# A change to a kernel

A Trainium2 kernel in raw Bass. Each change is traced through the code before it is run; then its result is given, and at the end why.

## The inputs

From the reference program:

~~~python
kernel_name = 'mk_gnn_preln_d1_gnn_r8_2f9736'
~~~

The reference program's inputs, by name, type and shape:

~~~text
x: float32 [6250, 160]
src: int32 [206250]
dst: int32 [206250]
edge_attr_10: float32 [206250, 10]
edge_attr_4: float32 [206250, 4]
node_vec1: float32 [6250, 1]
L0_gnn_W_si0: float32 [64, 64]
L0_gnn_W_si1: float32 [32, 32]
L0_gnn_W_l1_0: float32 [64, 64]
L0_gnn_W_l1_1: float32 [32, 32]
L0_gnn_W_l2_00: float32 [64, 64]
L0_gnn_W_l2_10: float32 [32, 64]
L0_gnn_W_l2_01: float32 [64, 32]
L0_gnn_W_l2_11: float32 [32, 32]
L0_gnn_W_fc1: float32 [10, 100]
L0_gnn_W_fc2: float32 [100, 192]
~~~

## The kernel

This version passes the check below. Parts that the changes do not touch are left out, as marked.

~~~python
import numpy as np
import concourse.bass as bass
from concourse import mybir
from contextlib import ExitStack
P = 128
N = 6250
E = 206250
MUL0, MUL1 = 64, 32
C = MUL0 + 3 * MUL1
N_BASIS, N_RADIAL = 10, 100
NW = 2 * MUL0 + 2 * MUL1
BLOCKS = -(-N // P)
CHUNK = 7
CHUNKS = BLOCKS // CHUNK
assert CHUNKS % 2
STORES = CHUNKS + 1
Z = MUL0 + 2 * MUL1
assert Z == P
UNITS = [(0, 2), (2, 4), (4, 6), (6, CHUNK)]
NU = len(UNITS)
assert NU % 2 == 0
assert CHUNKS * CHUNK == BLOCKS
NP = BLOCKS * P
T = 4
W = 32
V = 5
G = 4
HALF = 2
TURNS = -(-E // (P * T * G))
GROUPS = TURNS * G
TILES = GROUPS * T
EDGE_GROUPS = -(-E // (P * T))
LEFT = EDGE_GROUPS - (TURNS - 1) * G
PAIRS = TURNS // 2
assert TURNS == 2 * PAIRS + 1
LAG = 3
IN_LOOP = PAIRS - LAG
assert IN_LOOP == BLOCKS - 2 and 2 <= LEFT
FIN = 6 * W
EP = TILES * P
GE = T * P
NA = N + W
M = 2 * P
TRASH = NP
ND = NP + P
EPS = 1e-5
K_RADIAL = float(np.sqrt(2.0) / np.sqrt(N_BASIS))
K_SUM = float(0.5 / np.sqrt(16.0) / np.sqrt(MUL0 + MUL1) / np.sqrt(N_RADIAL))
K_DOT = float(1.0 / np.sqrt(3.0))
F32 = mybir.dt.float32
I32 = mybir.dt.int32
ALU = mybir.AluOpType
ACT = mybir.ActivationFunctionType
AX = mybir.AxisListType
def gnn_layer(nc, x, src, dst, radial, attr, avec, w_lin, w_lin_z, w_self, w_self_z, w_last, wf1, wf2, out):
    ctx = ExitStack()
    with ctx:
        def sb(name, shape, dt=F32):
            return ctx.enter_context(nc.sbuf_tensor(name, shape, dt))
        def sem(name):
            return ctx.enter_context(nc.semaphore(name))
        table = nc.dram_tensor("table", (NP, C), F32).ap()
        sums_d = nc.dram_tensor("sums_d", (ND, 4 * P), F32).ap()
        acc = sb("acc", [P, 4, NA])
        xres = sb("xres", [P, BLOCKS, C])
        a_sb = sb("a_sb", [P, BLOCKS])
        dst_i = sb("dst_i", [P, TILES], I32)
        dst_rel = sb("dst_rel", [P, TILES])
        base_f = sb("base_f", [1, GROUPS])
        base_i = sb("base_i", [1, GROUPS], I32)
        iota_i = sb("iota_i", [P, W], I32)
        iota_w = sb("iota_w", [P, W])
# ... lines 73 to 82 left out
        w_out = sb("w_out", [P, 4, C])
        stats = sb("stats", [P, CHUNK, 6])
        mean_var = sb("mean_var", [P, CHUNK, 2])
        eps = sb("eps", [P, 1])
        std = sb("std", [P, CHUNK])
        early = sb("early", [P, 1])
        rstd = sb("rstd", [P, BLOCKS])
        shift = sb("shift", [P, BLOCKS])
        hid = sb("hid", [P, CHUNK, C])
        hid_t = sb("hid_t", [P, 2, 2, 2 * P])
        idx = sb("idx", [P, 2, HALF * T], I32)
# ... lines 94 to 101 left out
        fin_in = sb("fin_in", [P, 4, P])
        l_st = y[:, :, :, :].rearrange("p g t c -> p (g t c)")[:, 0:2 * CHUNK * C].rearrange("p (n b c) -> p n b c", n=2, b=CHUNK)
        least = acc[:, 0, 0:TILES].bitcast(I32)
        above = msg[:, :, :, :].rearrange("p s t m -> p (s t m)")[:, 0:TILES].bitcast(I32)
        spare = msg[:, 1, :, :].rearrange("p t m -> p (t m)")
        full, sums = spare[:, 0:4 * P], spare[:, 4 * P:8 * P]
        spare = hot[:, 1, :, :, :].rearrange("p t v w -> p (t v w)")
        same, same_before, dst_bc = (spare[:, n * P:(n + 1) * P] for n in range(3))
        lower = sb("lower", [P, P])
        dst_col = sb("dst_col", [P, 1])
        repeats = sb("repeats", [P, 1])
        trash_i = sb("trash_i", [P, 1], I32)
        trash = sb("trash", [P, 1])
        away = sb("away", [P, 1])
        idx_sum = sb("idx_sum", [P, 1], I32)
        rows_in = y[:, 0, :, :].rearrange("p t c -> p (t c)")[:, 0:4 * P]
        def ps(name, shape):
            return ctx.enter_context(nc.psum_tensor(name, shape, F32))
        ps_h = ps("ps_h", [P, 2, 512])
        ps_w = ps("ps_w", [P, 2, T, 256])
        ps_s = ps("ps_s", [P, 2, 512])
        sp_passed, dve_passed, pool_passed = sem("sp_passed"), sem("dve_passed"), sem("pool_passed")
        ld_x = sem("ld_x")
        ld_dst = sem("ld_dst")
        ld_a = sem("ld_a")
        ld_w = sem("ld_w")
        ld_wnode = sem("ld_wnode")
        zeroed = sem("zeroed")
        consts = sem("consts")
        dst_step = sem("dst_step")
        base_bc = sem("base_bc")
        flag_sum = sem("flag_sum")
        flag_set = sem("flag_set")
        order_step = sem("order_step")
        w_scaled = sem("w_scaled")
        w_end_scaled = sem("w_end_scaled")
        bn_done = sem("bn_done")
        aggr_done = sem("aggr_done")
        std_done = sem("std_done")
        rstd_done = sem("rstd_done")
        norm_done = sem("norm_done")
        hid_done = sem("hid_done")
        tr_done = sem("tr_done")
        hidt_done = sem("hidt_done")
# ... lines 146 to 168 left out
        fin_copied = sem("fin_copied")
        fin_mm = sem("fin_mm")
        fin_done = sem("fin_done")
        stored = sem("stored")
        table_v = table.rearrange("(b p) c -> p b c", p=P)
        x_v = x.rearrange("(b p) c -> p b c", p=P)
        out_v = out.rearrange("(b p) c -> p b c", p=P)
        base_ps = ps_w[:, 0, 2:4, :].rearrange("p a c -> p (a c)")
        flag_ps = ps_w[0:1, 1, 3, 0:1]
        def last_products(b):
            return ps_h[:, b - IN_LOOP, 2 * P:2 * P + C]
        def by_path(eng, windowed, general):
            eng.wait_ge(flag_set, 1)
            outside = eng.value_load(flag_i[0:1, 0:1], min_val=0, max_val=3 * P)
            with eng.If(outside):
                general()
            with eng.Else():
                windowed()
        block = ctx.enter_context(nc.Block())
        @block.sync
        def _(sp):
            def load_x(c, first):
                if not first:
                    sp.wait_ge(ld_x, 16 * c)
                    sp.sem_inc(sp_passed, 1)
                at = bass.ds(c * CHUNK, CHUNK)
                sp.dma_start(xres[:, at, :], x_v[:, at, :]).then_inc(ld_x, 16)
            load_x(0, True)
            with sp.Fori(1, CHUNKS) as c:
                load_x(c, False)
            def load_half(i, c, first):
                k = i * 2 + c
                if not first:
                    sp.wait_ge(fc1_done, (k - 1) * HALF)
                    sp.sem_inc(sp_passed, 1)
                sp.dma_start(rad[:, c, :], radial[:, bass.ds(k * HALF * GE, HALF * GE)]).then_inc(ld_rad[c], 16)
                if not first:
                    for j in range(HALF * c, HALF * c + HALF):
                        sp.wait_ge(gathered[j], i * (16 * T))
                    sp.sem_inc(sp_passed, 1)
                sp.dma_start(idx[:, c, :], src[:, bass.ds(k * HALF * T, HALF * T)]).then_inc(ld_idx[c], 16)
                if not first:
                    sp.wait_ge(msg_done, (k - 1) * HALF * 4)
                    sp.sem_inc(sp_passed, 1)
                sp.dma_start(attr_sb[:, c, :, :], attr[:, bass.ds(k * HALF * T, HALF * T), :]).then_inc(ld_attr[c], 16)
            for c in range(2):
                load_half(0, c, True)
            def store_table(c, stores, parity, lo, hi):
                sp.wait_ge(l_done, c * NU + NU)
                sp.sem_inc(sp_passed, 1)
                if stores is not None:
                    sp.wait_ge(table_out, stores * 16)
                sp.dma_start(table_v[:, bass.ds(c * CHUNK + lo, hi - lo), :], l_st[:, parity, lo:hi, :]).then_inc(table_out, 16)
            store_table(0, None, 0, 0, CHUNK)
            store_table(1, 1, 1, 0, CHUNK)
            with sp.Fori(1, CHUNKS // 2) as t:
                for parity in range(2):
                    store_table(t * 2 + parity, t * 2 + parity, parity, 0, CHUNK)
            for units, (lo, hi) in enumerate(UNITS):
                sp.wait_ge(l_done, (CHUNKS - 1) * NU + units + 1)
                sp.sem_inc(sp_passed, 1)
                sp.dma_start(table_v[:, (CHUNKS - 1) * CHUNK + lo:(CHUNKS - 1) * CHUNK + hi, :],
                             l_st[:, (CHUNKS - 1) % 2, lo:hi, :]).then_inc(table_end, 16)
            def store_out(c, lo, hi):
                sp.wait_ge(fin_done, c * CHUNK + hi)
                sp.sem_inc(sp_passed, 1)
                at = bass.ds(c * CHUNK + lo, hi - lo)
                sp.dma_start(out_v[:, at, :], xres[:, at, :]).then_inc(stored, 16)
            def store_rest(begin):
                with sp.Fori(begin, CHUNKS - 1) as c:
                    store_out(c, 0, CHUNK)
                store_out(CHUNKS - 1, 0, CHUNK - 1)
                store_out(CHUNKS - 1, CHUNK - 1, CHUNK)
            def store_block(b):
                sp.wait_ge(fin_done, b + 1)
                sp.sem_inc(sp_passed, 1)
                at = bass.ds(b, 1)
                sp.dma_start(out_v[:, at, :], xres[:, at, :]).then_inc(stored, 16)
            def windowed():
                for c in range(2):
                    load_half(1, c, False)
                def pair(k):
                    for i in (k * 2, k * 2 + 1):
                        for c in range(2):
                            load_half(i, c, False)
                with sp.Fori(1, LAG + 1) as k:
                    pair(k)
                with sp.Fori(LAG + 1, PAIRS) as k:
                    pair(k)
                    store_block(k - (LAG + 1))
# ... lines 259 to 263 left out
            def general():
                for loaded in (ld_rad[0], ld_idx[0], ld_attr[0]):
                    sp.wait_ge(loaded, 16)
                sp.wait_ge(zeroed, 1)
                with sp.Fori(0, ND // P) as b:
                    sp.dma_start(sums_d[bass.ds(b * P, P), :], acc[:, 0, 0:4 * P]).then_inc(g_zeroed, 16)
                with sp.Fori(0, GROUPS) as g:
                    sp.wait_ge(g_free, g + 1)
                    sp.sem_inc(sp_passed, 1)
                    sp.dma_start(rad[:, 0, 0:GE], radial[:, bass.ds(g * GE, GE)]).then_inc(g_loaded, 16)
                    sp.dma_start(idx[:, 0, 0:T], src[:, bass.ds(g * T, T)]).then_inc(g_loaded, 16)
                    sp.dma_start(attr_sb[:, 0, 0:T, :], attr[:, bass.ds(g * T, T), :]).then_inc(g_loaded, 16)
                sp.wait_ge(g_turn, TILES + 1)
                with sp.Fori(0, BLOCKS) as b:
                    sp.wait_ge(g_block_free, b + 1)
                    sp.sem_inc(sp_passed, 1)
                    sp.dma_start(rows_in, sums_d[bass.ds(b * P, P), :]).then_inc(g_block_in, 16)
                store_rest(0)
                sp.wait_ge(stored, 16 * STORES)
            by_path(sp, windowed, general)
        @block.gpsimd
        def _(pool):
# ... lines 286 to 299 left out
            nc.gpsimd.iota(least[:, 0:ramp], pattern=[[P, PAIRS], [0, ramp // PAIRS]], base=-P * (LAG - 1),
                           channel_multiplier=0).then_inc(order_step, 1)
            nc.gpsimd.iota(least[:, ramp:TILES], pattern=[[0, TILES - ramp]], base=P * (IN_LOOP + 1),
                           channel_multiplier=0).then_inc(order_step, 1)
            pool.wait_ge(order_step, 2)
            pool.wait_ge(ld_dst, 16)
            nc.gpsimd.tensor_copy(base_f[:, :], dst_i[0:1, 0:TILES:T]).then_inc(dst_step, 1)
            nc.gpsimd.tensor_copy(dst_rel[:, :], dst_i[:, :]).then_inc(dst_step, 1)
            nc.gpsimd.tensor_tensor(above, dst_i[:, :], least, ALU.subtract).then_inc(order_step, 1)
            pool.wait_ge(ld_w, 80)
            for n, (part, scale) in enumerate(((wself[:, 0:MUL0], MUL0 ** -0.5), (wself[:, MUL0:P], MUL1 ** -0.5),
# ... lines 311 to 316 left out
            def table_stored():
                pool.wait_ge(table_out, 16 * (CHUNKS - 1))
                pool.wait_ge(table_end, 16 * NU)
            def gather_group(i, j, first, landed):
                if j % HALF == 0:
                    pool.wait_ge(ld_idx[j // HALF], i * 16 + 16)
                if not first:
                    pool.wait_ge(msg_done, (i * G + j - G + 1) * 4)
                    pool.sem_inc(pool_passed, 1)
                for t in range(T):
                    col = (j % HALF) * T + t
                    nc.gpsimd.indirect_dma_start(
                        out=y[:, j, t, :], out_offset=None, in_=table,
                        in_offset=bass.IndirectOffsetOnAxis(ap=idx[:, j // HALF, col:col + 1], axis=0),
                    ).then_inc(landed[t], 16)
            def windowed():
                table_stored()
                for j in range(G):
                    gather_group(0, j, True, [gathered[j]] * T)
                with pool.Fori(1, TURNS - 1) as i:
                    for j in range(G):
                        gather_group(i, j, False, [gathered[j]] * T)
                for j in range(LEFT - 1):
                    gather_group(TURNS - 1, j, False, [gathered[j]] * T)
                gather_group(TURNS - 1, LEFT - 1, False, [last_rows[t // 2] for t in range(T)])
            def general():
                table_stored()
                pool.wait_ge(g_zeroed, 16 * (ND // P))
                pool.sem_inc(g_turn, 1)
                with pool.Fori(0, GROUPS) as g:
                    pool.wait_ge(g_loaded, g * 48 + 48)
                    pool.sem_inc(pool_passed, 1)
                    for t in range(T):
                        nc.gpsimd.indirect_dma_start(
                            out=y[:, 0, t, :], out_offset=None, in_=table,
                            in_offset=bass.IndirectOffsetOnAxis(ap=idx[:, 0, t:t + 1], axis=0),
                        ).then_inc(g_rows, 16)
                    for t in range(T):
                        n = g * T + t
                        pool.wait_ge(g_taken, n + 1)
                        pool.sem_inc(pool_passed, 1)
                        nc.gpsimd.indirect_dma_start(
                            out=sums_d, out_offset=bass.IndirectOffsetOnAxis(ap=idx_sum[:, :], axis=0),
                            in_=sums, in_offset=None, compute_op=ALU.add,
                        ).then_inc(g_added, 16)
                        pool.wait_ge(g_added, n * 16 + 16)
                        pool.sem_inc(g_turn, 1)
            by_path(pool, windowed, general)
        @block.scalar
        def _(act):
            act.dma_start(wl[:, :], w_lin).then_inc(ld_wnode, 16)
            act.dma_start(wlz[:, :], w_lin_z).then_inc(ld_wnode, 16)
            act.dma_start(a_sb[:, :], avec).then_inc(ld_a, 16)
            act.dma_start(dst_i[:, :], dst).then_inc(ld_dst, 16)
            act.dma_start(wself[:, :], w_self).then_inc(ld_w, 16)
            act.dma_start(wselfz[:, :], w_self_z).then_inc(ld_w, 16)
            act.dma_start(w_out[:, :, :], w_last).then_inc(ld_w, 16)
            act.dma_start(w_fc1[:, :], wf1).then_inc(ld_w, 16)
            act.dma_start(w_fc2[:, :], wf2).then_inc(ld_w, 16)
            act.wait_ge(consts, 3)
            def deviation(c):
                act.wait_ge(aggr_done, c + 1)
                nc.scalar.activation(std[:, :], mean_var[:, :, 1], ACT.Sqrt, bias=eps[:, :], scale=1.0).then_inc(std_done, 1)
            def normalize(b, n):
                at = bass.ds(b, 1)
                nc.scalar.activation(hid[:, n, :], xres[:, at, :].rearrange("p b c -> p (b c)"), ACT.Relu,
                                     bias=shift[:, at], scale=rstd[:, at]).then_inc(hid_done, 1)
            def chunk(c, last):
                def move(u):
                    lo, hi = UNITS[u]
                    act.wait_ge(tr_done, c * NU + u + 1)
                    nc.scalar.activation(hid_t[:, u % 2, 0:hi - lo, :], ps_h[:, u % 2, 0:(hi - lo) * 2 * P].rearrange("p (b k) -> p b k", k=2 * P),
                                         ACT.Copy).then_inc(hidt_done, 1)
                for u in range(NU):
                    if u < NU - 1:
                        for b in range(*UNITS[u + 1]):
                            normalize(c * CHUNK + b, b)
                    elif not last:
                        act.wait_ge(norm_done, c + 2)
                        for b in range(*UNITS[0]):
                            normalize((c + 1) * CHUNK + b, b)
                    move(u)
                    if u == 1 and not last:
                        deviation(c + 1)
            nc.scalar.activation(early[:, :], eps[:, :], ACT.Sqrt)
            deviation(0)
            act.wait_ge(norm_done, 1)
            for b in range(*UNITS[0]):
                normalize(b, b)
            chunk(0, False)
            with act.Fori(1, CHUNKS - 1) as c:
                chunk(c, False)
            chunk(CHUNKS - 1, True)
            def relu(g, s, first):
                act.wait_ge(fc1_done, g + 1)
                if not first:
                    act.wait_ge(fc2_done, g - 1)
                nc.scalar.activation(hr[:, s, :], ps_h[0:N_RADIAL, s, 0:GE], ACT.Relu, scale=K_RADIAL).then_inc(relu_done, 1)
            def move_block(b, n, bank):
                act.wait_ge(tr_done, b + (CHUNKS * NU + 1))
                nc.scalar.activation(hid_t[:, n, 0, :], ps_h[:, bank, 0:2 * P], ACT.Copy).then_inc(hidt_done, 1)
            def copy_block(b):
                nc.scalar.activation(fin_in[:, :, :], acc[:, :, bass.ds(b * P, P)], ACT.Copy).then_inc(fin_copied, 1)
            def windowed():
                def pair(k, first, finish):
                    for j in range(2 * G):
                        relu(k * (2 * G) + j, j % 2, first and j < 2)
                        if finish and j == 1:
                            normalize(k - LAG, 0)
                        if finish and j == 2:
                            move_block(k - LAG, 0, 1)
                        if finish and j == 3:
                            act.wait_ge(acc_done, k * (8 * G))
                            copy_block(k - LAG)
                pair(0, True, False)
                with act.Fori(1, LAG) as k:
                    pair(k, False, False)
                with act.Fori(LAG, PAIRS) as k:
                    pair(k, False, True)
                for j in range(LEFT):
                    relu((TURNS - 1) * G + j, j % 2, False)
# ... lines 438 to 442 left out
                copy_block(IN_LOOP)
                act.wait_ge(acc_done, 4 * EDGE_GROUPS)
                act.wait_ge(fin_mm, IN_LOOP + 1)
                copy_block(IN_LOOP + 1)
            def general():
                with act.Fori(0, GROUPS) as g:
                    act.wait_ge(g_fc1, g + 1)
                    nc.scalar.activation(hr[:, 0, :], ps_h[0:N_RADIAL, 0, 0:GE], ACT.Relu, scale=K_RADIAL).then_inc(g_relu, 1)
                act.wait_ge(g_block_free, BLOCKS + 1)
                normalize(0, 0)
                move_block(0, 0, 0)
                copy_block(0)
                with act.Fori(1, BLOCKS) as b:
                    act.wait_ge(fin_mm, b)
                    normalize(b, 0)
                    move_block(b, 0, 0)
                    copy_block(b)
            by_path(act, windowed, general)
        @block.vector
        def _(dve):
            def statistics(c, some):
                for b in some:
                    nc.vector.bn_stats(stats[:, b, :], xres[:, bass.ds(c * CHUNK + b, 1), :].rearrange("p b c -> p (b c)")).then_inc(bn_done, 1)
            def aggregate(c):
                dve.wait_ge(bn_done, c * CHUNK + CHUNK)
                dve.sem_inc(dve_passed, 1)
                for b in range(CHUNK):
                    ins = nc.vector.bn_aggr(mean_var[:, b, :], stats[:, b, :])
                ins.then_inc(aggr_done, 1)
            def normalizers(c):
                dve.wait_ge(std_done, c + 1)
                at = bass.ds(c * CHUNK, CHUNK)
                nc.vector.reciprocal(rstd[:, at], std[:, :]).then_inc(rstd_done, 1)
                dve.wait_ge(rstd_done, c + 1)
                nc.vector.scalar_tensor_tensor(shift[:, at], mean_var[:, :, 0], -1.0, rstd[:, at], ALU.mult, ALU.mult).then_inc(norm_done, 1)
            def take(c, parity, u, first):
                if not first and u == 0:
                    dve.wait_ge(table_out, c * 16 - 16)
                lo, hi = UNITS[u]
                dve.wait_ge(node_mm, c * NU + u + 1)
                nc.vector.tensor_tensor(l_st[:, parity, lo:hi, :], ps_w[:, u % 2, 0:hi - lo, 0:C],
                                        a_sb[:, bass.ds(c * CHUNK + lo, hi - lo)].unsqueeze(2).to_broadcast([P, hi - lo, C]),
                                        ALU.mult).then_inc(l_done, 1)
            dve.wait_ge(ld_x, 16)
            statistics(0, range(CHUNK))
            aggregate(0)
            dve.wait_ge(ld_wnode, 32)
            for part, scale in ((wl[:, 0:MUL0], MUL0 ** -0.5), (wl[:, MUL0:P], MUL1 ** -0.5), (wlz[:, :], MUL1 ** -0.5)):
                nc.vector.tensor_scalar(part, part, float(scale), None, ALU.mult).then_inc(w_scaled, 1)
            normalizers(0)
            dve.wait_ge(ld_a, 16)
            dve.wait_ge(ld_dst, 16)
            nc.vector.tensor_copy(base_i[:, :], dst_i[0:1, 0:TILES:T])
            def distances():
                dve.wait_ge(base_bc, 1)
                dve.wait_ge(dst_step, 2)
                by_group = dst_rel[:, :].rearrange("p (g t) -> p g t", t=T)
                nc.vector.tensor_tensor(by_group, by_group, base_ps[:, 0:GROUPS].unsqueeze(2).to_broadcast([P, GROUPS, T]),
                                        ALU.subtract).then_inc(dst_step, 1)
            def farthest():
                dve.wait_ge(dst_step, 3)
                nc.vector.tensor_reduce(span[:, 0:1], dst_rel[:, :], AX.X, ALU.max).then_inc(dst_step, 1)
            def nearest():
                nc.vector.tensor_reduce(span[:, 1:2], dst_rel[:, :], AX.X, ALU.min).then_inc(dst_step, 1)
            def lowest():
                dve.wait_ge(order_step, 3)
                nc.vector.tensor_reduce(span[:, 2:3], above, AX.X, ALU.min).then_inc(dst_step, 1)
            def outside():
                dve.wait_ge(dst_step, 6)
                nc.vector.tensor_scalar(span[:, 3:4], span[:, 0:1], float(W) - 0.5, None, ALU.is_gt).then_inc(dst_step, 1)
                nc.vector.tensor_scalar(span[:, 4:6], span[:, 1:3], -0.5, None, ALU.is_lt).then_inc(dst_step, 1)
            def chunk(c, parity, first, last, between={}):
                if not last:
                    dve.wait_ge(ld_x, c * 16 + 32)
                for u in range(NU):
                    if not last:
                        if u == 0:
                            statistics(c + 1, range(0, 4))
                        if u == 1:
                            statistics(c + 1, range(4, CHUNK))
                            aggregate(c + 1)
                        if u == 2:
                            normalizers(c + 1)
                    take(c, parity, u, first)
                    if u in between:
                        between[u]()
            chunk(0, 0, True, False, {2: distances})
            chunk(1, 1, True, False, {0: farthest, 1: nearest, 2: lowest})
            with dve.Fori(1, CHUNKS // 2) as t:
                for parity in range(2):
                    chunk(t * 2 + parity, parity, False, False)
            def take_flag():
                dve.wait_ge(flag_sum, 1)
                nc.vector.tensor_copy(flag_i[:, :], flag_ps).then_inc(flag_set, 1)
            chunk(CHUNKS - 1, (CHUNKS - 1) % 2, False, True, {0: outside, 2: take_flag})
            dve.wait_ge(consts, 9)
            dve.wait_ge(zeroed, 1)
            def attr_of(j, a, b, lo=0, hi=T):
                return attr_sb[:, j // HALF, (j % HALF) * T + lo:(j % HALF) * T + hi, a:b]
            def edge_dots(j, lo=0, hi=T):
                nc.vector.tensor_tensor(dots[:, lo:hi, :, :], vectors(j, lo, hi),
                                        attr_of(j, 1, 4, lo, hi).unsqueeze(3).to_broadcast([P, hi - lo, 3, MUL1]),
                                        ALU.mult).then_inc(dots_done, 1)
            def sum_dots(lo=0, hi=T):
                nc.vector.tensor_reduce(dot[:, lo:hi, :], dots[:, lo:hi, :, :].rearrange("p t d u -> p t u d"), AX.X, ALU.add).then_inc(dot_done, 1)
            def vectors(j, lo, hi):
                return y[:, j, lo:hi, MUL0:C].rearrange("p t (d u) -> p t d u", d=3)
            def scalar_products(j, s, lo=0, hi=T):
                nc.vector.tensor_tensor(msg[:, s, lo:hi, 0:2 * MUL0].rearrange("p t (k u) -> p t k u", k=2),
                                        ps_w[:, s, lo:hi, 0:2 * MUL0].rearrange("p t (k u) -> p t k u", k=2),
                                        y[:, j, lo:hi, 0:MUL0].unsqueeze(2).to_broadcast([P, hi - lo, 2, MUL0]), ALU.mult).then_inc(msg_done, 1)
            def vector_products(j, s, lo=0, hi=T):
                nc.vector.tensor_tensor(msg[:, s, lo:hi, 2 * MUL0:M - MUL1].rearrange("p t (d u) -> p t d u", d=3),
                                        ps_w[:, s, lo:hi, 2 * MUL0:NW - MUL1].unsqueeze(2).to_broadcast([P, hi - lo, 3, MUL1]),
                                        vectors(j, lo, hi), ALU.mult).then_inc(msg_done, 1)
            def dot_products(s, lo=0, hi=T):
                nc.vector.tensor_tensor(msg[:, s, lo:hi, M - MUL1:M], ps_w[:, s, lo:hi, NW - MUL1:NW], dot[:, lo:hi, :], ALU.mult).then_inc(msg_done, 1)
            def which(g, s):
                nc.vector.tensor_tensor(hot[:, s, :, 0, :], iota_w[:, :].unsqueeze(1).to_broadcast([P, T, W]),
                                        dst_rel[:, bass.ds(g * T, T)].unsqueeze(2).to_broadcast([P, T, W]),
                                        ALU.is_equal).then_inc(hot_done, 1)
            def weigh(g, j, s):
                dve.wait_ge(hot_done, g + 1)
                nc.vector.tensor_tensor(hot[:, s, :, 1:V, :], hot[:, s, :, 0:1, :].to_broadcast([P, T, 4, W]),
                                        attr_of(j, 0, 4).unsqueeze(3).to_broadcast([P, T, 4, W]), ALU.mult).then_inc(msg_done, 1)
            def messages(i, j):
                g, s = i * G + j, j % 2
# ... lines 570 to 599 left out
            def finish(b, frm):
                xr = xres[:, bass.ds(b, 1), :].rearrange("p b c -> p (b c)")
                nc.vector.scalar_tensor_tensor(xr, frm, a_sb[:, bass.ds(b, 1)], xr, ALU.mult, ALU.add).then_inc(fin_done, 1)
            def accumulate(g, s, base, first, block=None):
                dve.wait_ge(win_done, g + 1)
                if block is not None:
                    finish(block, ps_s[:, s, FIN:FIN + C])
                if not first:
                    dve.wait_ge(acc_done, g * 4)
                p = ps_s[:, s, :]
                for rows, slots, cols in ((slice(0, MUL0), slice(0, 1), slice(0, W)),
                                          (slice(MUL0, P), slice(0, 3), slice(W, 4 * W)),
                                          (slice(0, 3 * MUL1), slice(3, 4), slice(5 * W, 6 * W)),
                                          (slice(3 * MUL1, P), slice(3, 4), slice(4 * W, 5 * W))):
                    to = acc[rows, slots, bass.ds(base, W)]
                    nc.vector.tensor_tensor(to, to, p[rows, cols].rearrange("p (v n) -> p v n", n=W), ALU.add).then_inc(acc_done, 1)
            def base_of(g):
                return dve.value_load(base_i[0:1, bass.ds(g, 1)], min_val=0, max_val=N - 1)
            def windowed():
                def pair(k, first, last_of_block):
                    for j in range(2 * G):
                        g = k * (2 * G) + j
                        messages(k * 2 + j // G, j % G)
                        if j >= 1 or not first:
                            accumulate(g - 1, (j - 1) % 2, base_of(g - 1), first and j == 1,
                                       k - LAG if last_of_block and j == 6 else None)
                pair(0, True, False)
                with dve.Fori(1, LAG) as k:
                    pair(k, False, False)
                with dve.Fori(LAG, PAIRS) as k:
                    pair(k, False, True)
                for j in range(LEFT):
                    g = (TURNS - 1) * G + j
# ... lines 633 to 642 left out
            def general():
                nc.vector.memset(full, 0.0)
                dve.sem_inc(g_free, 1)
                with dve.Fori(0, GROUPS) as g:
# ... lines 647 to 656 left out
                    for t in range(T):
                        n = g * T + t
                        nc.vector.tensor_copy(dst_col[:, :], dst_i[:, bass.ds(n, 1)])
                        dve.drain()
                        nc.vector.tensor_copy(dst_bc, dst_col[:, :].to_broadcast([P, P])).then_inc(g_col, 1)
                        dve.drain()
                        part = msg[:, 0, t, :]
# ... lines 664 to 688 left out
                with dve.Fori(0, BLOCKS) as b:
                    dve.wait_ge(g_block_turned, b + 1)
                    nc.vector.tensor_copy(acc[:, :, bass.ds(b * P, P)], ps_w[:, 0, :, 0:P]).then_inc(g_block_free, 1)
                with dve.Fori(0, BLOCKS) as b:
                    dve.wait_ge(fin_mm, b + 1)
# ... lines 694 to 696 left out
        def _(pe):
            pe.wait_ge(consts, 9)
            def turn(c, u, first=False):
                lo, hi = UNITS[u]
                pe.wait_ge(hid_done, c * CHUNK + hi)
                if not first:
                    pe.wait_ge(hidt_done, c * NU + u - 1)
                for n, b in enumerate(range(lo, hi)):
                    nc.tensor.transpose(ps_h[:, u % 2, n * 2 * P:n * 2 * P + P], hid[:, b, 0:P], ident[:, :])
                    ins = nc.tensor.transpose(ps_h[:, u % 2, n * 2 * P + P:(n + 1) * 2 * P], hid[:, b, C - P:C], ident[:, :])
                ins.then_inc(tr_done, 1)
            def chunk(c, first, last):
                def linear(u):
                    lo, hi = UNITS[u]
                    pe.wait_ge(hidt_done, c * NU + u + 1)
                    if u >= 2 or not first:
                        pe.wait_ge(l_done, c * NU + u - 1)
                    for n in range(hi - lo):
                        nc.tensor.matmul(ps_w[:, u % 2, n, 0:P], hid_t[:, u % 2, n, 0:P], wl[:, :], start=True, stop=True)
                        ins = nc.tensor.matmul(ps_w[:, u % 2, n, P:C], hid_t[:, u % 2, n, P:2 * P], wlz[:, :], start=True, stop=True)
                    ins.then_inc(node_mm, 1)
                for u in range(NU):
                    if u < NU - 1:
                        turn(c, u + 1, first and u == 0)
                    elif not last:
                        turn(c + 1, 0)
                    if first and u == 0:
                        pe.wait_ge(w_scaled, 3)
                    linear(u)
                    if first and u == 0:
                        pe.wait_ge(dst_step, 1)
                        nc.tensor.matmul(base_ps[:, 0:GROUPS], ones[0:1, :], base_f[:, :], start=True, stop=True).then_inc(base_bc, 1)
                    if last and u == 1:
                        pe.wait_ge(dst_step, 8)
                        for n in range(3):
                            ins = nc.tensor.matmul(flag_ps, ones[:, 0:1], span[:, 3 + n:4 + n], start=(n == 0), stop=(n == 2))
                        ins.then_inc(flag_sum, 1)
# ... lines 734 to 739 left out
            def fc1(i, j):
                if j % HALF == 0:
                    pe.wait_ge(ld_rad[j // HALF], i * 16 + 16)
                nc.tensor.matmul(ps_h[0:N_RADIAL, j % 2, 0:GE], w_fc1[:, :], rad[:, j // HALF, (j % HALF) * GE:(j % HALF + 1) * GE],
                                 start=True, stop=True).then_inc(fc1_done, 1)
            def fc2(g, s):
                pe.wait_ge(relu_done, g + 1)
                for t in range(T):
                    ins = nc.tensor.matmul(ps_w[:, s, t, 0:NW], hr[:, s, t * P:(t + 1) * P], w_fc2[:, :], start=True, stop=True)
                ins.then_inc(fc2_done, 1)
            def turn_block(b, n, bank):
                pe.wait_ge(hid_done, b + (BLOCKS + 1))
                nc.tensor.transpose(ps_h[:, bank, 0:P], hid[:, n, 0:P], ident[:, :])
                nc.tensor.transpose(ps_h[:, bank, P:2 * P], hid[:, n, C - P:C], ident[:, :]).then_inc(tr_done, 1)
            def last_linear(b, n, o):
                pe.wait_ge(fin_copied, b + 1)
                nc.tensor.matmul(o[:, 0:C], fin_in[:, 3, :], w_out[:, 3, :], start=True, stop=False)
                nc.tensor.matmul(o[:, 0:MUL0 + MUL1], fin_in[:, 0, :], w_out[:, 0, 0:MUL0 + MUL1], start=False, stop=False)
                for d in (1, 2):
                    at = slice(MUL0 + MUL1 * d, MUL0 + MUL1 * (d + 1))
                    nc.tensor.matmul(o[:, at], fin_in[:, d, :], w_out[:, d, at], start=False, stop=False)
                nc.tensor.matmul(o[:, 0:Z], hid_t[:, n, 0, 0:P], wself[:, :], start=False, stop=False)
                nc.tensor.matmul(o[:, Z:C], hid_t[:, n, 0, P:2 * P], wselfz[:, :], start=False, stop=True).then_inc(fin_mm, 1)
            def windows(g, s, first, block=None):
                pe.wait_ge(msg_done, g * 4 + 4)
                if not first:
                    pe.wait_ge(acc_done, (g - 1) * 4)
                if block is not None:
                    last_linear(block, 0, ps_s[:, s, FIN:FIN + C])
                for t in range(T):
                    nc.tensor.matmul(ps_s[:, s, 0:4 * W], msg[:, s, t, 0:P], hot[:, s, t, 1:V, :], start=(t == 0), stop=(t == T - 1))
                for t in range(T):
                    ins = nc.tensor.matmul(ps_s[:, s, 4 * W:6 * W], msg[:, s, t, P:M], hot[:, s, t, 0:2, :], start=(t == 0), stop=(t == T - 1))
                ins.then_inc(win_done, 1)
            def last_windows():
                g, s = EDGE_GROUPS - 1, (EDGE_GROUPS - 1) % 2
                pe.wait_ge(acc_done, (g - 1) * 4)
                for h in range(2):
                    pe.wait_ge(msg_done, g * 4 + 4 + 3 * h)
                    for t in range(h * (T // 2), (h + 1) * (T // 2)):
                        nc.tensor.matmul(ps_s[:, s, 0:4 * W], msg[:, s, t, 0:P], hot[:, s, t, 1:V, :],
                                         start=(t == 0), stop=(t == T - 1), skip_group_check=True)
                        ins = nc.tensor.matmul(ps_s[:, s, 4 * W:6 * W], msg[:, s, t, P:M], hot[:, s, t, 0:2, :],
                                               start=False, stop=(t == T - 1), skip_group_check=True)
                ins.then_inc(win_done, 1)
            def node_stage_left():
                pe.wait_ge(l_done, CHUNKS * NU)
            def windowed():
                def pair(k, first, finish):
                    for j in range(2 * G):
                        g = k * (2 * G) + j
                        if finish and j == 3:
                            pe.wait_ge(hidt_done, k - LAG + (CHUNKS * NU + 1))
                        fc1(k * 2 + j // G, j % G)
                        if first and j == 1:
# ... lines 795 to 813 left out
                for n, b in enumerate(range(IN_LOOP, BLOCKS)):
                    turn_block(b, n, n)
                pe.wait_ge(hidt_done, CHUNKS * NU + BLOCKS)
                last_linear(IN_LOOP, 0, last_products(IN_LOOP))
                windows(last - 1, (last - 1) % 2, False)
                last_windows()
                last_linear(IN_LOOP + 1, 1, last_products(IN_LOOP + 1))
            def general():
                node_stage_left()
                with pe.Fori(0, GROUPS) as g:
                    pe.wait_ge(g_loaded, g * 48 + 48)
                    nc.tensor.matmul(ps_h[0:N_RADIAL, 0, 0:GE], w_fc1[:, :], rad[:, 0, 0:GE], start=True, stop=True).then_inc(g_fc1, 1)
                    pe.wait_ge(g_relu, g + 1)
                    for t in range(T):
                        ins = nc.tensor.matmul(ps_w[:, 0, t, 0:NW], hr[:, 0, t * P:(t + 1) * P], w_fc2[:, :], start=True, stop=True)
                    ins.then_inc(g_fc2, 1)
                    for t in range(T):
# ... lines 831 to 833 left out
                        pe.wait_ge(g_full, n + 1)
                        nc.tensor.matmul(ps_s[:, 1, :], same, full, start=True, stop=True).then_inc(g_summed, 1)
                with pe.Fori(0, BLOCKS) as b:
                    pe.wait_ge(g_block_in, b * 16 + 16)
# ... lines 838 to 847 left out
ORDER = np.concatenate([np.arange(MUL0)] + [MUL0 + 3 * np.arange(MUL1) + d for d in range(3)])
def kernel(**inputs):
# ... lines 850 to 852 left out
    def by_tile(v, fill):
        padded = np.concatenate([v, np.broadcast_to(fill, (EP - E, *v.shape[1:])).astype(v.dtype)])
        return np.ascontiguousarray(np.moveaxis(padded.reshape(TILES, P, *v.shape[1:]), 0, 1))
    def padded_rows(v):
        return np.concatenate([v, np.zeros((NP - N, v.shape[1]), v.dtype)])
# ... lines 858 to 881 left out
        at = slice(MUL0 + MUL1 * d, MUL0 + MUL1 * (d + 1))
# ... lines 883 to 890 left out
    args = [nc.dram_tensor(f"in_{k}", a.shape, mybir.dt.from_np(a.dtype), kind="ExternalInput").ap() for k, a in arrays.items()]
    args.append(nc.dram_tensor("out", (NP, C), F32, kind="ExternalOutput").ap())
# ... lines 893 to 899 left out
~~~

## The check

Each version is built for the chip and then run in the instruction-level simulator with its race detector on. The run must end, and the outputs must be finite and agree with the reference within bounds. A version can fail by a data race, a semaphore race, a deadlock, NaN or inf, wrong values, a read of memory that it has not written, or a refusal by the build. The simulator fills memory that was never written with NaN and refuses most reads of bytes that still belong to an earlier tile.

## Change 1, to the kernel above

~~~diff
--- before.py
+++ after.py
@@ -121,7 +121,7 @@
         ps_w = ps("ps_w", [P, 2, T, 256])
         ps_s = ps("ps_s", [P, 2, 512])
         sp_passed, dve_passed, pool_passed = sem("sp_passed"), sem("dve_passed"), sem("pool_passed")
-        ld_x = sem("ld_x")
+        ld_x = [sem(f"ld_x{p}") for p in range(2)]
         ld_dst = sem("ld_dst")
         ld_a = sem("ld_a")
         ld_w = sem("ld_w")
@@ -187,15 +187,14 @@
         block = ctx.enter_context(nc.Block())
         @block.sync
         def _(sp):
-            def load_x(c, first):
-                if not first:
-                    sp.wait_ge(ld_x, 16 * c)
+            def load_x(c):
+                if c >= 2:
+                    sp.wait_ge(ld_x[c % 2], 16 * (c // 2))
                     sp.sem_inc(sp_passed, 1)
-                at = bass.ds(c * CHUNK, CHUNK)
-                sp.dma_start(xres[:, at, :], x_v[:, at, :]).then_inc(ld_x, 16)
-            load_x(0, True)
-            with sp.Fori(1, CHUNKS) as c:
-                load_x(c, False)
+                at = slice(c * CHUNK, (c + 1) * CHUNK)
+                sp.dma_start(xres[:, at, :], x_v[:, at, :]).then_inc(ld_x[c % 2], 16)
+            for c in range(CHUNKS):
+                load_x(c)
             def load_half(i, c, first):
                 k = i * 2 + c
                 if not first:
@@ -374,14 +373,16 @@
             act.dma_start(w_fc1[:, :], wf1).then_inc(ld_w, 16)
             act.dma_start(w_fc2[:, :], wf2).then_inc(ld_w, 16)
             act.wait_ge(consts, 3)
-            def deviation(c):
+            def deviation(c, first=False):
                 act.wait_ge(aggr_done, c + 1)
+                if not first:
+                    act.wait_ge(rstd_done, c)
                 nc.scalar.activation(std[:, :], mean_var[:, :, 1], ACT.Sqrt, bias=eps[:, :], scale=1.0).then_inc(std_done, 1)
             def normalize(b, n):
                 at = bass.ds(b, 1)
                 nc.scalar.activation(hid[:, n, :], xres[:, at, :].rearrange("p b c -> p (b c)"), ACT.Relu,
                                      bias=shift[:, at], scale=rstd[:, at]).then_inc(hid_done, 1)
-            def chunk(c, last):
+            def chunk(c, first, ahead, last):
                 def move(u):
                     lo, hi = UNITS[u]
                     act.wait_ge(tr_done, c * NU + u + 1)
@@ -396,17 +397,20 @@
                         for b in range(*UNITS[0]):
                             normalize((c + 1) * CHUNK + b, b)
                     move(u)
-                    if u == 1 and not last:
+                    if first and u == 0:
                         deviation(c + 1)
+                    if u == 2 and ahead:
+                        deviation(c + 2)
             nc.scalar.activation(early[:, :], eps[:, :], ACT.Sqrt)
-            deviation(0)
+            deviation(0, True)
             act.wait_ge(norm_done, 1)
             for b in range(*UNITS[0]):
                 normalize(b, b)
-            chunk(0, False)
-            with act.Fori(1, CHUNKS - 1) as c:
-                chunk(c, False)
-            chunk(CHUNKS - 1, True)
+            chunk(0, True, True, False)
+            with act.Fori(1, CHUNKS - 2) as c:
+                chunk(c, False, True, False)
+            chunk(CHUNKS - 2, False, False, False)
+            chunk(CHUNKS - 1, False, False, True)
             def relu(g, s, first):
                 act.wait_ge(fc1_done, g + 1)
                 if not first:
@@ -461,38 +465,44 @@
         @block.vector
         def _(dve):
             def statistics(c, some):
+                dve.wait_ge(ld_x[c % 2], 16 * (c // 2) + 16)
+                if c > 0:
+                    dve.wait_ge(aggr_done, c)
                 for b in some:
-                    nc.vector.bn_stats(stats[:, b, :], xres[:, bass.ds(c * CHUNK + b, 1), :].rearrange("p b c -> p (b c)")).then_inc(bn_done, 1)
+                    nc.vector.bn_stats(stats[:, b, :], xres[:, c * CHUNK + b, :]).then_inc(bn_done, 1)
             def aggregate(c):
                 dve.wait_ge(bn_done, c * CHUNK + CHUNK)
-                dve.sem_inc(dve_passed, 1)
+                if c > 0:
+                    dve.wait_ge(norm_done, c)
                 for b in range(CHUNK):
                     ins = nc.vector.bn_aggr(mean_var[:, b, :], stats[:, b, :])
                 ins.then_inc(aggr_done, 1)
             def normalizers(c):
                 dve.wait_ge(std_done, c + 1)
-                at = bass.ds(c * CHUNK, CHUNK)
+                at = slice(c * CHUNK, (c + 1) * CHUNK)
                 nc.vector.reciprocal(rstd[:, at], std[:, :]).then_inc(rstd_done, 1)
                 dve.wait_ge(rstd_done, c + 1)
                 nc.vector.scalar_tensor_tensor(shift[:, at], mean_var[:, :, 0], -1.0, rstd[:, at], ALU.mult, ALU.mult).then_inc(norm_done, 1)
-            def take(c, parity, u, first):
-                if not first and u == 0:
+            def take(c, u):
+                if c >= 2 and u == 0:
                     dve.wait_ge(table_out, c * 16 - 16)
                 lo, hi = UNITS[u]
                 dve.wait_ge(node_mm, c * NU + u + 1)
-                nc.vector.tensor_tensor(l_st[:, parity, lo:hi, :], ps_w[:, u % 2, 0:hi - lo, 0:C],
-                                        a_sb[:, bass.ds(c * CHUNK + lo, hi - lo)].unsqueeze(2).to_broadcast([P, hi - lo, C]),
+                nc.vector.tensor_tensor(l_st[:, c % 2, lo:hi, :], ps_w[:, u % 2, 0:hi - lo, 0:C],
+                                        a_sb[:, c * CHUNK + lo:c * CHUNK + hi].unsqueeze(2).to_broadcast([P, hi - lo, C]),
                                         ALU.mult).then_inc(l_done, 1)
-            dve.wait_ge(ld_x, 16)
             statistics(0, range(CHUNK))
             aggregate(0)
             dve.wait_ge(ld_wnode, 32)
             for part, scale in ((wl[:, 0:MUL0], MUL0 ** -0.5), (wl[:, MUL0:P], MUL1 ** -0.5), (wlz[:, :], MUL1 ** -0.5)):
                 nc.vector.tensor_scalar(part, part, float(scale), None, ALU.mult).then_inc(w_scaled, 1)
             normalizers(0)
+            statistics(1, range(CHUNK))
+            aggregate(1)
             dve.wait_ge(ld_a, 16)
-            dve.wait_ge(ld_dst, 16)
-            nc.vector.tensor_copy(base_i[:, :], dst_i[0:1, 0:TILES:T])
+            def bases():
+                dve.wait_ge(ld_dst, 16)
+                nc.vector.tensor_copy(base_i[:, :], dst_i[0:1, 0:TILES:T])
             def distances():
                 dve.wait_ge(base_bc, 1)
                 dve.wait_ge(dst_step, 2)
@@ -511,30 +521,31 @@
                 dve.wait_ge(dst_step, 6)
                 nc.vector.tensor_scalar(span[:, 3:4], span[:, 0:1], float(W) - 0.5, None, ALU.is_gt).then_inc(dst_step, 1)
                 nc.vector.tensor_scalar(span[:, 4:6], span[:, 1:3], -0.5, None, ALU.is_lt).then_inc(dst_step, 1)
-            def chunk(c, parity, first, last, between={}):
-                if not last:
-                    dve.wait_ge(ld_x, c * 16 + 32)
-                for u in range(NU):
-                    if not last:
-                        if u == 0:
-                            statistics(c + 1, range(0, 4))
-                        if u == 1:
-                            statistics(c + 1, range(4, CHUNK))
-                            aggregate(c + 1)
-                        if u == 2:
-                            normalizers(c + 1)
-                    take(c, parity, u, first)
-                    if u in between:
-                        between[u]()
-            chunk(0, 0, True, False, {2: distances})
-            chunk(1, 1, True, False, {0: farthest, 1: nearest, 2: lowest})
-            with dve.Fori(1, CHUNKS // 2) as t:
-                for parity in range(2):
-                    chunk(t * 2 + parity, parity, False, False)
             def take_flag():
                 dve.wait_ge(flag_sum, 1)
                 nc.vector.tensor_copy(flag_i[:, :], flag_ps).then_inc(flag_set, 1)
-            chunk(CHUNKS - 1, (CHUNKS - 1) % 2, False, True, {0: outside, 2: take_flag})
+            def chunk(c, between):
+                for u in range(NU):
+                    if u == (2 if c == 0 else 0) and c + 1 < CHUNKS:
+                        normalizers(c + 1)
+                    if u == 0 and c + 2 < CHUNKS:
+                        statistics(c + 2, range(0, 4))
+                    if u == 1 and c + 2 < CHUNKS:
+                        statistics(c + 2, range(4, CHUNK))
+                        if c > 0:
+                            aggregate(c + 2)
+                    if u == 3 and c == 0:
+                        aggregate(c + 2)
+                    take(c, u)
+                    if u in between:
+                        between[u]()
+            chunk(0, {})
+            chunk(1, {0: distances})
+            chunk(2, {0: farthest})
+            chunk(3, {0: nearest})
+            chunk(4, {0: lowest})
+            chunk(5, {})
+            chunk(6, {0: outside, 1: bases, 2: take_flag})
             dve.wait_ge(consts, 9)
             dve.wait_ge(zeroed, 1)
             def attr_of(j, a, b, lo=0, hi=T):
~~~

### Trace

1. Hunks in order.
 - `ld_x` becomes two semaphores, indexed by `c % 2`.
 - SP: the `load_x` loop is unrolled. From load 2 on, each waits on its own parity semaphore. It writes `xres`.
 - ACT: `deviation` gains a wait on `rstd_done` and moves. It is called for c+1 after unit 0 of chunk 0, and for c+2 after unit 2 of chunks 0 to 4. It touches `std` and `mean_var`.
 - DVE: `statistics` waits on `ld_x[c % 2]` and `aggr_done`. `aggregate` drops `dve_passed` and waits on `norm_done`. `normalizers` and `take` use Python slices. `statistics(1)` and `aggregate(1)` move in front of the chunks, and the copy into `base_i` moves into `bases()`.
 - DVE chunks: all seven are unrolled, running one chunk further ahead. `distances`, `farthest`, `nearest`, `lowest` and `bases` are redistributed.

2. Constants: BLOCKS = 49, CHUNK = 7, CHUNKS = 7, NU = 4, TURNS = 101, GROUPS = 404, TILES = 1616. The parity of chunk 6 is 0, so `c % 2` equals the old `parity` for every chunk.

3. Can a wait on `ld_x` be met by a mixture of two loads? The Trainium skill (DMA) says that two DMAs in flight on one semaphore can fill each other's count.
 - Loads 0 and 1 use different semaphores.
 - Load 2 is issued after `ld_x[0] >= 16`, load 3 after `ld_x[1] >= 16`, load 4 after `ld_x[0] >= 32`, and load 6 after `ld_x[0] >= 48`. Each semaphore thus has one load in flight.
 - `statistics(c)` waits for `16 * (c // 2) + 16`: 16, 16, 32, 32, 48, 48, 64 for c = 0 to 6. The final value of `ld_x[0]` is 4 * 16 = 64 and of `ld_x[1]` 48. Every threshold is reachable and means exactly that chunk's load.

4. Does ACT still read `xres` only after it landed? `normalize` of chunk c follows `norm_done >= c + 1`. That is incremented by `normalizers(c)`, which follows `std_done`, `aggr_done`, `bn_done` and hence the `ld_x` wait on DVE. The chain holds.

5. Can `stats` be overwritten while it is being read? `statistics(c)` waits `aggr_done >= c`, the increment on the last `bn_aggr` of chunk c-1. DVE is a strict FIFO queue, so the six before it are covered. With c = 2 the wait is 2, and `aggregate(1)` ran before `chunk(0, {})`. With c = 3 the wait is 3, and `aggregate(2)` ran at chunk 0, u = 3. Reads of `stats` follow `bn_done >= 7c + 7`; all seven of chunk 2 are issued at u = 0 and u = 1, giving 21. Closed.

6. Can `mean_var` be overwritten too early? It has one slot and two readers.
 - `aggregate(c)` waits `norm_done >= c`, so `normalizers(c-1)` has finished with the mean.
 - ACT's read of the variance in `deviation(c-1)` completed before `std_done >= c`, which `normalizers(c-1)` awaited.
 - `aggregate(2)` is at chunk 0, u = 3, after `normalizers(1)` at u = 2. `aggregate(3)` is at chunk 1, u = 1, after `normalizers(2)` at u = 0. `aggregate(6)` is at chunk 4, u = 1, after `normalizers(5)` at u = 0. The order suits in each case.

7. Can `std` be overwritten before its reciprocal? `deviation(c)` now waits `rstd_done >= c`, set by the reciprocal of chunk c-1. Only c = 0 skips this, and no reader exists then. The second reader inside `normalizers`, the `scalar_tensor_tensor`, reads `rstd` after `rstd_done >= c + 1`, and not `std`. Closed.

8. Does the new look-ahead deadlock? First trip.
 - Preamble: `aggr_done` = 1, ACT `deviation(0)` gives `std_done` = 1, `normalizers(0)` gives `norm_done` = 1, and `aggregate(1)` gives `aggr_done` = 2.
 - ACT chunk 0, u = 0: blocks 2 and 3, `move(0)`, then `deviation(1)` with `aggr_done >= 2` and `rstd_done >= 1`, both met. `std_done` = 2.
 - DVE u = 0 and 1: `statistics(2)`, then takes on `node_mm` 1 and 2, from moves 0 and 1. At u = 2, `normalizers(1)` finds `std_done` = 2. `take(0, 2)` needs `node_mm` 3, hence `move(2)`, which precedes ACT's `deviation(2)`.
 - `deviation(2)` waits `aggr_done >= 3`. DVE raises it at u = 3 before `take(0, 3)`. ACT then passes `norm_done >= 2`, already met, and normalizes blocks 7 and 8. PE's `turn(1, 0)` gets `hid_done >= 9`, and `linear(3)` gets `hidt_done >= 4`.
 There is no cycle.

9. Middle and last trips. In chunk 1 DVE starts with `normalizers(2)`, with `std_done` = 3 coming from chunk 0 of ACT. `aggregate(3)` at u = 1 gives `aggr_done` = 4, needed by ACT `deviation(3)` at u = 2. ACT's u = 3 wait `norm_done >= 3` was met at DVE's u = 0. Chunk 4: ACT makes `deviation(6)`; DVE did `aggregate(6)` at u = 1. Chunk 5: DVE `normalizers(6)` makes `norm_done` = 7, the value that ACT's u = 3 awaits. ACT's loop covers 1 to 4, then 5 and 6 separately. Each deviation 0 to 6 occurs once.

10. Does the later `distances` lose its PSUM operand? `base_ps` is `ps_w[:, 0, 2:4, :]`: 512 fp32, the second 2 KiB bank of slot 0. `linear` writes only n = 0 or 1, at most 416 columns, in the first bank. PE writes `base_ps` in chunk 0 and `base_bc` orders the read. `fc2` writes that bank later; in the general branch this follows `node_stage_left`, `l_done >= 28`. The windowed entry is partly left out. The flag matmuls at PE chunk 6 use slot 1's second bank and wait `dst_step >= 8`, later than `distances`.

11. Do the `dst_step` counts still hold? Pool makes 2, `distances` 3 (chunk 1), `farthest` 4 (chunk 2), `nearest` 5 (chunk 3), `lowest` 6 (chunk 4), `outside` 7 and 8 (chunk 6, u = 0). `outside` waits 6. PE's wait for 8 stands after `linear(1)` of chunk 6, and DVE does `outside` right after `take(6, 0)`. `take(6, 1)` needs only `node_mm` 26, incremented before the flag wait. `take_flag` after `take(6, 2)` finds `flag_sum`. `above` lives in `msg`, whose printed DVE writers come after the chunks.

12. Is `base_i` written visibly before its first read? The copy has no increment, and `value_load(base_i...)` is a sequencer read. `bases` is at chunk 6, u = 1, and the copy with `then_inc(flag_set, 1)` is at u = 2 on the same FIFO engine. `by_path` has `eng.wait_ge(flag_set, 1)` before `windowed`. That completion covers the earlier copy. `dst_i` was loaded, as `ld_dst` is waited on. Closed by the flag wait.

13. `take`: the `table_out` wait is kept for c >= 2, u = 0, with 16 for c = 2 and 80 for c = 6, as before. `a_sb` follows the retained `ld_a` wait.

14. Removed `dve_passed` and the smaller `sp_passed` count: no printed line waits on either. The operands have the same shapes, `xres[:, c * CHUNK + b, :]` being [128, 160], so legality is unaffected. One semaphore is added; no space grows.

15. Weighing. The riskiest accesses are the single-slot `std` and `mean_var` under a two-chunk look-ahead, closed by `act.wait_ge(rstd_done, c)` and `dve.wait_ge(norm_done, c)`. The moved `base_i` copy is closed by `flag_set`. No fault was met; the forecast is that the version passes, with slight doubt left for the omitted lines.

Verdict before the run: it passes the check (chance of passing: 88 in 100).

### Result

The version passed the check. It also gave the right result on a Trainium2 chip.

## Why change 1 passed

A near version failed with a data race:

~~~text
RaceCondition: Single-core race (core 0)
WRITE(mean_var) without proper synchronization with prior op READ(mean_var) which is DVE instruction #44, but this WRITE is only synchronized with DVE instructions through #43.
Prior Instruction I-1382 : DVE TensorScalarPtr wait:S[rstd_done]>=2 out=[dt.float32@shift_set+7:[[49, 128], [1, 7]]] in=[dt.float32@mean_var_set:[[14, 128], [2, 7]], -1, dt.float32@rstd_set+7:[[49, 128], [1, 7]]] op0=AluOpType.mult reverse0=False op1=AluOpType.mult reverse1=False apply_transpose=False is_tensor_scalar_addr=False is_scalar_tensor_tensor=True is_tensor_tensor_scan=False negate_second_output=False  update:S[norm_done]++1
[cut]
~~~

From that version to this one:

~~~diff
--- before.py
+++ after.py
@@ -473,5 +473,6 @@
             def aggregate(c):
                 dve.wait_ge(bn_done, c * CHUNK + CHUNK)
-                dve.sem_inc(dve_passed, 1)
+                if c > 0:
+                    dve.wait_ge(norm_done, c)
                 for b in range(CHUNK):
                     ins = nc.vector.bn_aggr(mean_var[:, b, :], stats[:, b, :])
~~~

The easiest break is the single `mean_var` slot. `scalar_tensor_tensor` in `normalizers(c-1)` reads its mean while `aggregate(c)` overwrites it.

Before the change, `take(c+1, 0)` stood between the read in `normalizers(c+1)` and the next aggregate. Its `node_mm` wait ran back through PE and ACT to `act.wait_ge(norm_done, c + 2)`, so the read was finished. In the new order `aggregate(2)` comes at chunk 0, u = 3, right after `take(0, 2)`, whose `node_mm >= 3` needs only chunk 0 blocks. Its `bn_done >= 21` is met by instructions issued before `normalizers(1)`.

The near version shows this. The reader in its message writes `shift_set+7` and waits `S[rstd_done]>=2`: chunk 1's shift, DVE #44. The WRITE is covered only through #43, likely the reciprocal awaited by `dve.wait_ge(rstd_done, c + 1)`. The writer is likely the first `bn_aggr` of `aggregate(2)`. The line `dve.wait_ge(norm_done, c)` waits for 2 there, which is #44's own increment. Aggregates 1 and 3 to 6 also follow a later `bn_stats` whose `bn_done` they await.

Deciding rule: a same-engine reuse on DVE needs a completion wait or an explicit drain. The message states it for this write after read; the Trainium skill (VectorE) measures only the read after write. The added wait cannot hang: `normalizers(c-1)` always precedes `aggregate(c)` on DVE.

The trace in hindsight. The forecast was right. Step 6 decided it: it placed `aggregate(2)` at chunk 0, u = 3, after `normalizers(1)` at u = 2, and closed the overwrite with `norm_done >= c`. It did not see that this one trip alone depends on the new line. Step 7 did the same for `std` with `rstd_done`, and step 8 ruled out a cycle on the first trip.

Step 12 assumed the DVE call of `by_path`, which is left out; step 10 noted that the windowed entry is partly left out. The pass settles both doubts for the path that was run; which path that was is not printed.

To carry over. When producer stages on one engine are moved ahead across a single-slot buffer, check for each trip whether a wait still covers the last reader's own increment. A wait met by instructions issued before that reader does not cover it.
